# A change to a kernel

A Trainium2 kernel in raw Bass. Each change is traced through the code before it is run; then its result is given, and at the end why.

## The inputs

The reference program's inputs, by name, type and shape:

~~~text
x: float32 [64, 64, 128]
ctx_1024: float32 [64, 64, 128]
g_xattn: float32 [2]
g_ffn: float32 [2]
L0_xattn_Wq: float32 [128, 128]
L0_xattn_Wk: float32 [128, 128]
L0_xattn_Wv: float32 [128, 128]
L0_xattn_Wo: float32 [128, 128]
L0_ffn_ln1_w: float32 [2, 128]
L0_ffn_ln1_b: float32 [2, 128]
L0_ffn_ln2_w: float32 [2, 128]
L0_ffn_ln2_b: float32 [2, 128]
L0_ffn_wq: float32 [2, 128, 128]
L0_ffn_wk: float32 [2, 128, 128]
L0_ffn_wv: float32 [2, 128, 128]
L0_ffn_wo: float32 [2, 128, 128]
L0_ffn_bq: float32 [2, 128]
L0_ffn_bk: float32 [2, 128]
L0_ffn_bv: float32 [2, 128]
L0_ffn_bo: float32 [2, 128]
L0_ffn_gate_w: float32 [2, 128, 8]
L0_ffn_gate_b: float32 [2, 8]
L0_ffn_e_w1: float32 [2, 8, 128, 512]
L0_ffn_e_b1: float32 [2, 8, 512]
L0_ffn_e_w2: float32 [2, 8, 512, 128]
L0_ffn_e_b2: float32 [2, 8, 128]
L1_xattn_Wi_w: float32 [8, 384]
L1_xattn_Wi_b: float32 [8]
L1_xattn_Wf_w: float32 [8, 384]
L1_xattn_Wf_b: float32 [8]
L1_xattn_gn_w: float32 [128]
L1_xattn_gn_b: float32 [128]
L1_ffn_weight_int8: int8 [128, 128]
L1_ffn_weight_scale: float32 [128, 1]
L1_ffn_bias: float32 [128]
~~~

## The kernel

This version passes the check below. Parts that the changes do not touch are left out, as marked.

~~~python
from contextlib import ExitStack
import concourse.bass as bass
from concourse import mybir
P = 128
NSEQ, SEQ, D = 64, 64, 128
TOK = NSEQ * SEQ
NT = TOK // P
SPT = P // SEQ
HEADS, HD = 16, 8
MH, MHD = 8, 16
NE, DFF = 8, 512
CH = DFF // P
BLK = 512
NB = TOK // BLK
SUB = BLK // P
# ... lines 16 to 27 left out
ITEMS = 2 * NSEQ
QUAD = 4
QN = QUAD * SEQ
NQUAD = (ITEMS + (QUAD - 1) * NE) // QUAD
PLACES = QUAD * NQUAD
EPS = 1e-5
# ... lines 34 to 43 left out
AXX = mybir.AxisListType.X
def seen(eng, sem, value):
    if isinstance(value, int) and value <= 0:
        return
    eng.wait_ge(sem, value)
def capped(value, most):
    return min(value, most) if isinstance(value, int) else value
def arrived(t, par, each):
    return (t - par) * (each // 2) + each
def pipeline(eng, steps, n=NT, unroll=4):
    last = max(step[0] for step in steps)
    head = (last + unroll) // unroll * unroll
    def call(step, t, k):
        step[1](t, k % 2, *(k % buffers for buffers in step[2:]))
    for i in range(head):
        for step in steps:
            if i >= step[0]:
                call(step, i - step[0], i - step[0])
    with eng.Fori(head // unroll, n // unroll, 1) as turn:
        i0 = turn * unroll
        for u in range(unroll):
            for step in steps:
                call(step, i0 + (u - step[0]), u - step[0])
    for i in range(n // unroll * unroll, n + last):
        for step in steps:
            if 0 <= i - step[0] < n:
                call(step, i - step[0], i - step[0])
def build(nc, A, out):
    with ExitStack() as ctx:
        def sb(name, shape, dt=F32):
            return ctx.enter_context(nc.sbuf_tensor(name, shape, dt))
# ... lines 75 to 78 left out
        def tile(buf, t):
            return buf[:, bass.ds(t * P, P)]
        x_res = sb("x_res", [P, NT * D])
        inner_all = sb("inner_all", [P, TOK + QN])
        h_all = sb("h_all", [P, TOK + QN])
        inner, h_t = inner_all[:, 0:TOK], h_all[:, 0:TOK]
# ... lines 85 to 98 stand in the diff
        rows = sb("rows", [1, 1024])
        rowb = sb("rowb", [P, 5 * D + 20])
# ... lines 101 to 103 left out
        ident = sb("ident", [P, P])
        identb = sb("identb", [P, P], BF16)
        ones_row = sb("ones_row", [1, P])
# ... lines 107 to 109 left out
        kmask4 = sb("kmask4", [P, 4, SEQ])
# ... lines 111 to 120 left out
        before = sb("before", [NSEQ, NSEQ])
# ... lines 122 to 128 left out
        mean = sb("mean", [P, NT])
# ... lines 130 to 133 left out
        rstd = sb("rstd", [P, NT])
        xn = sb("xn", [P, 2, D])
        xcts = sb("xcts", [P, 2, 2, P])
# ... lines 137 to 143 stand in the diff
        km = kbd[:, :, :, :].rearrange("p b a n -> p b (a n)").rearrange("p b (s h k) -> p b s h k", s=SPT, h=8)
        vst = sb("vst", [P, VBUFS, SPT, HEADS // 2, 2, HD + 1])
        obias = sb("obias", [P, LAYERS, D])
        vbd16 = sb("vbd16", [P, 2, SPT, MH, MHD + 1])
        rowmax = sb("rowmax", [P, 2, HEADS])
        work = sb("work", [P, 2 * CH * BLK])
        wraw = work[:, 2048:2560].rearrange("p (k d) -> p k d", k=4)
        hx = work[:, 0:2 * BLK].rearrange("p (b n) -> p b n", b=2)
        onehot_b = work[:, :].rearrange("p (b j n) -> p b j n", b=4, n=P)
# ... lines 153 to 158 stand in the diff
        shifted = work[:, 0:2048].rearrange("p (b n) -> p b n", b=2)
        probs = work[:, 2048:4096].rearrange("p (b n) -> p b n", b=2)
# ... lines 161 to 163 left out
        probs_t = sb("probs_t", [P, 2, 1024])
        gels = probs_t[:, :, :]
# ... lines 166 to 171 stand in the diff
        first = sb("first", [P, NT])
        best1 = sb("best1", [P, NT])
# ... lines 174 to 206 left out
        row_from = sb("row_from", [P, NTURN], U32)
        xg = sb("xg", [P, XBUFS, D])
# ... lines 209 to 214 stand in the diff
        avec = cw
        maxes = cand
# ... lines 217 to 227 left out
        ps_t = psum("ps_t", 1024)
        ps_o = psum("ps_o", 512)
        ps_x = psum("ps_x", 512)
        ps_a = psum("ps_a", 512)
        ps_v = psum("ps_v", 512)
        x_d = nc.dram_tensor("x_rows", (TOK, D), F32, kind="Internal").ap()
        y_d = nc.dram_tensor("y_rows", (YROWS, D), F32, kind="Internal").ap()
        ps_s3 = ps_s[:, :].rearrange("p (r n) -> p r n", r=2)
        names = """x_loaded weights_loaded b2b_loaded ffn_w_loaded pool_const setup_t setup_copied dve_setup
        bn_done stat_link vare_ready std_ready rstd_ready xn_ready xt_ready xts_ready ctx_used
        scores_begun proj_ready k_ready qk_ready kbd_ready vbd_ready scores_ready max_ready shifted_ready probs_ready
        pt_ready pts_ready yt_ready yts_ready o_ready recip_ready y_ready outp_ready x_updated bias_added
# ... lines 240 to 247 stand in the diff
        S = {n: sem(n) for n in names.split()}
        ctx_loaded = [S["ctx0_loaded"], S["ctx1_loaded"]]
        dup_loaded = [S["dup0_loaded"], S["dup1_loaded"]]
        out_stored = [S["out0_stored"], S["out1_stored"]]
        xg_loaded = [S["xg0_loaded"], S["xg1_loaded"], S["xg2_loaded"], S["xg3_loaded"]]
        y_stored = [S["y0_stored"], S["y1_stored"], S["y2_stored"], S["y3_stored"]]
# ... lines 254 to 261 stand in the diff
        out_v = out.rearrange("(u v s) i d -> u (s i) v d", v=QT, s=SPT)
        CONSTS = []
        block = ctx.enter_context(nc.Block())
        ROUTE_EXP = 12
        ROUTE_COUNTS = ROUTE_EXP + 3
# ... lines 267 to 273 stand in the diff
        def vec(kind, l):
            c = 2 * kind + l
# ... lines 276 to 279 left out
        R_GNW, R_GNB, R_WS, R_B1, R_GB1, R_G, R_GB0 = 0, D, 2 * D, 3 * D, 4 * D, 4 * D + 8, 4 * D + 12
        R_BO, R_GI = 4 * D + 20, 6 * D + 20
# ... lines 282 to 285 left out
        for name, at in row_loads:
# ... lines 287 to 290 left out
            flat = ap.rearrange("a b -> (b a)") if len(ap.shape) == 2 else ap
# ... lines 292 to 311 left out
        def _(sp):
# ... lines 313 to 315 left out
            def ctx_load(base):
                def fn(t, par):
                    seen(sp, S["ctx_used"], base + t - 1)
                    sp.dma_start(ctx_in[:, par, :], ctx_v[bass.ds(t, 1), :, :].rearrange("a p d -> p (a d)")
                                 ).then_inc(ctx_loaded[par], 16)
                return fn
# ... lines 322 to 334 left out
            sp.wait_ge(S["xn_ready"], PRE0 + NT)
            sp.dma_start(x_d.rearrange("(t p) d -> p t d", p=P), h_t.rearrange("p (t d) -> p t d", d=D)
                         ).then_inc(S["xa_stored"], 16)
            def turn_store(t, par, slot_):
                sp.wait_ge(S["turn_y"], t + 1)
                sp.dma_start(y_d[bass.ds(t * TURN, TURN), :], ty[:, slot_, :]).then_inc(y_stored[slot_], 16)
# ... lines 341 to 347 stand in the diff
                sp.dma_start(out_v[bass.ds(t, 1), :, :, :].rearrange("a p v d -> p (a v) d"),
                             o3[:, par, :].rearrange("p (v d) -> p v d", v=QT)
                             ).then_inc(out_stored[par], 16)
            pipeline(sp, [(0, store)], NT // QT)
            for par in range(2):
                sp.wait_ge(out_stored[par], 16 * (NT // QT // 2))
        @block.gpsimd
        def _(pool):
            n = [0]
            def fresh(ins):
                n[0] += 1
                ins.then_inc(S["pool_const"], 1)
                pool.wait_ge(S["pool_const"], n[0])
# ... lines 361 to 379 left out
            def other_constants():
# ... lines 381 to 388 left out
                head_mask(kmask4, 4, MHD, SEQ, 4 * MHD)
                fresh(pool.memset(vmask16[:, :, :], 0.0))
# ... lines 391 to 397 stand in the diff
                        v = vbd16[half * 64:(half + 1) * 64, par, :, :, MHD:MHD + 1].rearrange(
                            "p s (n g) o -> p s n g o", g=2)[:, :, :, 1 - half, :]
# ... lines 400 to 484 left out
            def quad_rows(t, par):
                seen(pool, S["quad_hid"], t - 1)
                for g in range(QUAD):
                    q = pool.value_load(col_of[0:1, bass.ds(QUAD * t + g, 1)], min_val=0, max_val=TOK + QN - SEQ)
                    i = pool.tensor_copy(hs[:, par, g * SEQ:(g + 1) * SEQ], h_all[:, bass.ds(q, SEQ)])
# ... lines 490 to 511 stand in the diff
                pool.tensor_tensor(vbd16[:, par, :, :, 0:MHD].rearrange("p s h d -> p (s h) d"),
                                   ctx_dup[:, par, :, :].rearrange("p s (h d) -> p (s h) d", d=MHD),
                                   vmask16[:, :, :], ALU.mult).then_inc(S["vb16_ready"], 1)
            def adiag_step(t, par):
                seen(pool, S["a_ready"], t - 1)
# ... lines 517 to 534 stand in the diff
                pool.tensor_tensor(o3[:, par, :], o1[:, par, :], x_res[:, bass.ds(t * QW, QW)], ALU.add
                                   ).then_inc(S["o3_ready"], 1)
            pipeline(pool, [(0, finish)], NT // QT)
        @block.scalar
        def _(act):
            for dst, src in small_loads[N_WLOADS // 2:]:
                act.dma_start(dst, src).then_inc(S["weights_loaded"], 16)
            act.dma_start(b2b[:, :, :], A["L0_ffn_e_b2"][0:1, :, :].to_broadcast([P, NE, D])).then_inc(S["b2b_loaded"], 16)
            k = [0]
            def copied(dst, src):
                k[0] += 1
                act.wait_ge(S["setup_t"], k[0])
                nc.scalar.copy(dst, src).then_inc(S["setup_copied"], 1)
            copied(wx[:, :, :].rearrange("p a d -> p (a d)"), ps_s[:, 0:4 * D])
            copied(rowb[:, 512:532], ps_v[:, 0:20])
            act.wait_ge(S["setup_copied"], 2)
# ... lines 551 to 566 stand in the diff
                        i = nc.scalar.activation(xts[:, par, :], ps_x[:, 0:P], ACT.Identity,
                                                 bias=vec(vk + 1, l), scale=vec(vk, l))
                    i.then_inc(S["xts_ready"], 1)
                return fn
            def evac_qkv(base, l):
                def fn(t, par, slot):
                    act.wait_ge(S["proj_ready"], ATT[base] + t + 1)
                    seen(act, S["scores_ready"], ATT[base] + t - 1)
                    dst = kts[:, par, :, :].rearrange("p s k -> p (s k)")
                    if l is None:
                        nc.scalar.copy(dst, ps_a[:, P:2 * P]).then_inc(S["k_ready"], 1)
# ... lines 578 to 580 left out
                    if l is None:
                        nc.scalar.copy(qts[:, par, :], ps_a[:, 0:P]).then_inc(S["qk_ready"], 1)
# ... lines 583 to 585 left out
                    for g in range(2):
                        h_ = slice(64 * g, 64 * g + 64)
# ... lines 588 to 611 left out
            def pre_affine(g):
                act.wait_ge(S["pre_tr"], g + 1)
                seen(act, S["logits_ps"], g - 1)
                nc.scalar.activation(hx[:, g % 2, :], (ps_x, ps_a)[g % 2][:, :], ACT.Identity, bias=vec(3, 0),
                                     scale=vec(2, 0)).then_inc(S["pre_sb"], 1)
# ... lines 617 to 620 left out
            def turn_affine(t, par):
                act.wait_ge(S["turn_tr"], t + 1)
                nc.scalar.activation(txs[:, par, :], (ps_x, ps_a)[par][:, 0:TURN], ACT.Identity, bias=vec(3, 0),
                                     scale=vec(2, 0)).then_inc(S["turn_x"], 1)
# ... lines 625 to 668 left out
            act.wait_ge(S["ffn_w_loaded"], 16 * 4)
# ... lines 670 to 713 stand in the diff
            def unshift(t, par):
# ... lines 715 to 718 left out
            def evac_q8(t, par):
                act.wait_ge(S["q8t_ps"], t + 1)
                seen(act, S["acc8_ready"], t - 1)
                nc.scalar.copy(q8t[:, par, :], q8ps[par]).then_inc(S["q8t_ready"], 1)
            pipeline(act, [(3, evac_q8), (1, unshift)], NT // QT)
        @block.tensor
        def _(pe):
            pe.wait_ge(S["pool_const"], CONSTS[0])
            pe.wait_ge(S["weights_loaded"], 16 * N_WLOADS)
            def mm(o, a, b, start=True, stop=True):
                return nc.tensor.matmul(o, a, b, start=start, stop=stop, skip_group_check=True)
            for k in range(4):
                i = nc.tensor.transpose(ps_s[:, k * D:(k + 1) * D], wraw[:, k, :], ident[:, :])
            i.then_inc(S["setup_t"], 1)
            mm(ps_v[:, 0:20], ones_row[:, :], rows[:, 512:532]).then_inc(S["setup_t"], 1)
# ... lines 734 to 742 stand in the diff
                pe.wait_ge(S["setup_copied"], 4)
# ... lines 744 to 746 left out
                i.then_inc(S["setup_t"], 1)
# ... lines 748 to 754 stand in the diff
                def fn(t, par):
                    pe.wait_ge(S["xn_ready"], nbase + t + 1)
                    nc.tensor.transpose(ps_x[:, 0:P], xn[:, par, :], ident[:, :]).then_inc(S["xt_ready"], 1)
                return fn
            def project(base, l):
                w = (lambda k: wx[:, k, :]) if l is None else (lambda k: wself[:, l, k, :])
                def fn(t, par):
                    pe.wait_ge(S["xts_ready"], TB[base] + t + 1)
# ... lines 763 to 766 left out
                    for s in range(SPT):
                        for g in range(2):
                            at = 2 * P + s * SEQ
# ... lines 770 to 773 left out
            def scores(base, masked):
                def fn(t, par):
                    pe.wait_ge(S["kbd_ready"], ATT[base] + t + 1)
                    seen(pe, S["shifted_ready"], ATT[base] + t)
                    pe.sem_inc(S["scores_begun"], 1)
                    for s in range(SPT if masked else 0):
                        for r in range(2):
                            h_ = slice(64 * r, 64 * r + 64)
                            mm(ps_s3[64 * s:64 * s + 64, r, :], identb[h_, h_],
                               causal[h_, :, :].rearrange("p a b -> p (a b)"), True, False)
                    for s in range(SPT):
                        for r in range(2):
                            h_ = slice(64 * r, 64 * r + 64)
# ... lines 787 to 910 left out
            def quad_second(t, par):
# ... lines 912 to 917 left out
                i.then_inc(S["quad_out"], 1)
            pe.wait_ge(S["tables_ready"], 1)
            pipeline(pe, [(3, quad_second), (1, quad_hidden)], NQUAD, 2)
            pe.wait_ge(S["quad_added"], NQUAD)
            for b in range(NB):
                seen(pe, S["rows_added"], b - 1)
                for k in range(SUB):
# ... lines 925 to 937 stand in the diff
            pe.wait_ge(S["avec_ready"], 1)
            def decay_step(t, par):
                pe.wait_ge(S["adiag_ready"], t + 1)
# ... lines 941 to 943 left out
                mm(a, block_ones[:, :], adiag[:, par, :, :].rearrange("p a b -> p (a b)"), False, True
                   ).then_inc(S["a_ready"], 1)
            def scores16(t, par):
# ... lines 947 to 955 stand in the diff
                seen(pe, S["pts_ready"], ATT["m"] + t - 1)
# ... lines 957 to 959 left out
                i.then_inc(S["pt_ready"], 1)
# ... lines 961 to 972 stand in the diff
            nc.tensor.transpose(ps_a[0:1, 0:P], amax[:, :], ident[:, :]).then_inc(S["amrow_ps"], 1)
            pe.wait_ge(S["scale_ready"], 1)
            mm(ps_v[:, 0:1], ones_row[:, :], am1[:, 0:1]).then_inc(S["scale_ps"], 1)
# ... lines 976 to 990 left out
        def _(dve):
# ... lines 992 to 1000 left out
            def row_stats(k):
                n = [STAT_LINKS * k]
                def link(i):
                    n[0] += 1
                    i.then_inc(S["stat_link"], 1)
                    dve.wait_ge(S["stat_link"], n[0])
# ... lines 1007 to 1014 left out
                V.tensor_scalar(vare[:, :], var[:, :], EPS, None, ALU.add).then_inc(S["vare_ready"], 1)
                assert n[0] == STAT_LINKS * (k + 1)
                dve.wait_ge(S["std_ready"], k + 1)
                V.reciprocal(rstd[:, :], std[:, :]).then_inc(S["rstd_ready"], 1)
# ... lines 1019 to 1025 stand in the diff
                return fn
            def shift_step(base):
                def fn(t, par):
                    dve.wait_ge(S["scores_ready"], ATT[base] + t + 1)
                    s3 = ps_s[:, :].rearrange("p (h k) -> p h k", k=SEQ)
                    V.tensor_reduce(rowmax[:, par, :], s3, AXX, ALU.max).then_inc(S["max_ready"], 1)
                    dve.wait_ge(S["max_ready"], ATT[base] + t + 1)
                    V.tensor_tensor(shifted[:, par, :].rearrange("p (h k) -> p h k", k=SEQ), s3,
                                    rowmax[:, par, :].unsqueeze(2).to_broadcast([P, HEADS, SEQ]), ALU.subtract
                                    ).then_inc(S["shifted_ready"], 1)
                return fn
            def y_step(base):
                def fn(t, par):
                    dve.wait_ge(S["o_ready"], ATT[base] + t + 1)
                    o3_ = ps_o[:, 0:HEADS * (HD + 1)].rearrange("p (h d) -> p h d", h=HEADS)
                    V.reciprocal(recip[:, par, :].unsqueeze(2), o3_[:, :, HD:HD + 1]).then_inc(S["recip_ready"], 1)
                    dve.wait_ge(S["recip_ready"], ATT[base] + t + 1)
# ... lines 1043 to 1069 left out
            def best_two(rows_, n, l):
                k = [ROUTE_AT(l, 0)]
                def link(i):
                    k[0] += 1
                    i.then_inc(S["route_link"], 1)
                    dve.wait_ge(S["route_link"], k[0])
                r = slice(0, rows_)
                lg, c1, c2 = logits[r, 0:n, :], cw[r, 0:n, :], oneh[r, 0:n, :]
                def wide(v):
                    return v[r, 0:n].unsqueeze(2).to_broadcast([rows_, n, NE])
# ... lines 1080 to 1127 left out
                def link(i):
                    k[0] += 1
                    i.then_inc(S["slot_link"], 1)
                    dve.wait_ge(S["slot_link"], k[0])
# ... lines 1132 to 1245 left out
                def link(i):
                    k[0] += 1
                    i.then_inc(S["place_link"], 1)
                    dve.wait_ge(S["place_link"], k[0])
# ... lines 1250 to 1282 left out
            def add_quad(t, par):
                q = [dve.value_load(col_of[0:1, bass.ds(QUAD * t + g, 1)], min_val=0, max_val=TOK + QN - SEQ)
                     for g in range(QUAD)]
                dve.wait_ge(S["quad_out"], t + 1)
# ... lines 1287 to 1293 left out
            dve.wait_ge(S["quad_added"], NQUAD)
            for b in range(NB):
                dve.wait_ge(S["rows_ps"], b + 1)
                c = slice(b * BLK, (b + 1) * BLK)
                V.scalar_tensor_tensor(x_res[:, c], ps_s3[:, b % 2, :], tg[:, 2:3], x_res[:, c], ALU.mult, ALU.add
# ... lines 1299 to 1310 stand in the diff
            V.scalar_tensor_tensor(lsig[:, :, :], gf, 0.0, gtmp[:, :, :], ALU.min, ALU.subtract
                                   ).then_inc(S["gate_link"], 1)
            dve.wait_ge(S["csum_ps"], 1)
            V.tensor_copy(csum[:, :, :].rearrange("p t h -> p (t h)"), ps_v[:, 0:NT * MH]).then_inc(S["gate_link"], 1)
            dve.wait_ge(S["gate_link"], 3)
            V.tensor_tensor(avec[:, :, :], gi, csum[:, :, :], ALU.subtract).then_inc(S["avec_ready"], 1)
# ... lines 1317 to 1329 stand in the diff
                seen(dve, S["pt_ready"], ATT["m"] + t - 1)
# ... lines 1331 to 1337 stand in the diff
                    k[0] += 1
                    i.then_inc(S["gn_link"], 1)
# ... lines 1340 to 1376 stand in the diff
            V.tensor_reduce(xscale[:, 1:2], inner[:, :], AXX, ALU.max).then_inc(S["fin_link"], 1)
            dve.wait_ge(S["fin_link"], 2)
# ... lines 1379 to 1381 left out
            V.tensor_reduce(am1[:, 1:2], amrow[:, :], AXX, ALU.max).then_inc(S["fin_link"], 1)
            dve.wait_ge(S["fin_link"], 3)
            V.tensor_scalar(am1[:, 0:1], am1[:, 1:2], 1.0 / 127.0, EPS, ALU.mult, ALU.max).then_inc(S["scale_ready"], 1)
            dve.wait_ge(S["scale_ps"], 1)
            V.tensor_copy(xscale[:, 0:1], ps_v[:, 0:1]).then_inc(S["fin_link"], 1)
            dve.wait_ge(S["fin_link"], 4)
            V.reciprocal(xscale[:, 1:2], xscale[:, 0:1]).then_inc(S["fin_link"], 1)
# ... lines 1389 to 1426 left out
~~~

## The check

Each version is built for the chip and then run in the instruction-level simulator with its race detector on. The run must end, and the outputs must be finite and agree with the reference within bounds. A version can fail by a data race, a semaphore race, a deadlock, NaN or inf, wrong values, a read of memory that it has not written, or a refusal by the build. The simulator fills memory that was never written with NaN and refuses most reads of bytes that still belong to an earlier tile.

## Change 1, to the kernel above

~~~diff
--- before.py
+++ after.py
@@ -85,14 +85,13 @@
         w12 = sb("w12", [P, 2 * NE * DFF])
         w1 = w12[:, 0:NE * DFF].rearrange("p (e n) -> p e n", e=NE)
         w2 = w12[:, NE * DFF:2 * NE * DFF].rearrange("p (e c d) -> p e c d", e=NE, c=CH)
-        o_all = w12[:, 0:NT * MH * (MHD + 1)].rearrange("p (t h d) -> p t h d", t=NT, h=MH)
         wx = sb("wx", [P, 4, D])
         wself = sb("wself", [P, LAYERS, 4, D])
         gatew = sb("gatew", [P, LAYERS, NE])
         vecs = sb("vecs", [78, D])
         vec_t = sb("vec_t", [P, 78])
         wg_raw = sb("wg_raw", [2 * MH, 3, D])
-        wg_t = sb("wg_t", [P, 3, 2 * MH])
+        wg_t = sb("wg_t", [P, 2, 2 * MH])
         w8 = sb("w8", [P, D // 4], I32)
         w8f = sb("w8f", [P, D])
         w8t = sb("w8t", [P, D], BF16)
@@ -137,7 +136,6 @@
         xts, cts = xcts[:, :, 0, :], xcts[:, :, 1, :]
         ctx_in = sb("ctx_in", [P, 2, D])
         ctx_dup = sb("ctx_dup", [P, 2, SPT, D])
-        qbd = sb("qbd", [P, 2, 2, P])
         qts = sb("qts", [P, 2, P])
         kts = sb("kts", [P, 2, SPT, SEQ])
         kbd = sb("kbd", [P, 2, 8, P])
@@ -153,6 +151,8 @@
         tw1s = work[:, 0:2 * DFF].rearrange("p (b n) -> p b n", b=2)
         tw2s = work[:, 2 * DFF:6 * DFF].rearrange("p (b n) -> p b n", b=4)
         xw = work[:, 0:2 * BLK].rearrange("p (b n) -> p b n", b=2)
+        ctx4 = work[:, 2 * BLK:4 * BLK].rearrange("p (b a d) -> p b a d", b=2, a=SUB)
+        km16 = kbd[:, :, 0:4, :].rearrange("p b a n -> p b (a n)").rearrange("p b (s h k) -> p b s h k", s=SPT, h=4)
         txs = work[:, 6 * DFF:6 * DFF + 2 * TURN].rearrange("p (b n) -> p b n", b=2)
         ty = work[:, 7 * DFF:7 * DFF + XBUFS * D].rearrange("p (b n) -> p b n", b=XBUFS)
         y_first, y_second = h_all[:, 0:TOK], w12[:, 0:TOK]
@@ -166,6 +166,7 @@
         onehot_a = probs_t[:, :, 0:COLS * NTURN].rearrange("p b (j n) -> p b j n", n=NTURN)
         recip = sb("recip", [P, 2, HEADS])
         y = sb("y", [P, 2, D])
+        squares = y
         yts = sb("yts", [P, 2, P])
         logits = sb("logits", [P, NT, NE])
         cand = sb("cand", [P, NT, NE])
@@ -209,6 +210,8 @@
         tb1s = sb("tb1s", [P, XBUFS, CH])
         tb2s = sb("tb2s", [P, XBUFS, D])
         gates = sb("gates", [P, NT, 2 * MH])
+        norm_col = sb("norm_col", [P, NT, MH])
+        head_sum = sb("head_sum", [P, 2, MH])
         gtmp = oneh
         lsig = logits
         csum = sb("csum", [P, NT, MH])
@@ -240,8 +243,8 @@
         pre_tr pre_sb logits_ps logits_sb route_link route_exp mask_ready rank_ps slot_link onehots_ready inv_used rows_known xa_stored turn_tr turn_x turn_w1 turn_w2 turn_hid turn_gelu turn_out turn_y first_added xg0_loaded xg1_loaded xg2_loaded xg3_loaded y0_stored y1_stored y2_stored y3_stored in0_loaded in1_loaded in2_loaded in3_loaded hmean_ready seqlog_ready
         place_ps place_link tables_ready w1s_ready w2s_ready hs_ready quad_hid quad_gelu quad_out quad_added
         rows_ps rows_added
-        gates_ps gates_sb xct_stored gate_link gexp_ready gln_ready
-        csum_ps avec_ready adiag_ready a_ready d_ready ctil_ready qcopy_ready o_stored negmd_ready emd_ready
+        xg_tr cg_tr xg_sb cg_sb gates_ps gates_sb gate_link gexp_ready gln_ready
+        csum_ps avec_ready adiag_ready a_ready d_ready ctil_ready qcopy_ready col_ready sum_ready cent_ready sqsum_ready gained negmd_ready emd_ready
         vb16_ready gn_link square_ready gve_ready gstd_ready fin_link qb_ready amax_ready amrow_ps
         amrow_done scale_ps scale_ready q8_ready q8t_ps q8t_ready acc8_ready o1_ready o3_ready xb_ready
         ctx0_loaded ctx1_loaded dup0_loaded dup1_loaded out0_stored out1_stored """
@@ -254,8 +257,10 @@
         in_loaded = [S["in0_loaded"], S["in1_loaded"], S["in2_loaded"], S["in3_loaded"]]
         CROSS, NORM0, SELF0, PRE0, SELF1, PRE1, MLSTM, NORM1 = (k * NT for k in range(8))
         ATT = {"x": 0, 0: NT, 1: 2 * NT, "m": 3 * NT}
-        TB = {"x": 0, 0: NT, 1: 2 * NT, "m": 3 * NT}
+        TB = {"x": 0, 0: NT, 1: 2 * NT}
         UPD = {"x": 0, 0: NT, 1: 4 * NT, "m": 5 * NT}
+        NCHUNK = 4
+        CHUNK = NT // NCHUNK
         x_v = A["x"].rearrange("(t s) i d -> (s i) t d", s=SPT)
         ctx_v = A["ctx_1024"].rearrange("(t s) i d -> t (s i) d", s=SPT)
         ctxd_v = A["ctx_1024"].rearrange("(t s) i d -> t i s d", s=SPT)
@@ -267,7 +272,6 @@
         ROUTE_LINKS = (ROUTE_EXP + 3, ROUTE_COUNTS + 6)
         STAT_LINKS = 6
         PLACE_TABLES = 14
-        GN_CENTRED = 7
         def ROUTE_AT(l, k):
             return sum(ROUTE_LINKS[:l]) + k
         q8ps = [bank[:, :].bitcast(BF16)[:, 0:QW] for bank in (ps_x, ps_a)]
@@ -341,7 +345,13 @@
             pipeline(sp, [(0, turn_store, XBUFS)], NTURN)
             sp.wait_ge(S["x_updated"], UPD[0] + NT + 2 * NT)
             expert_load(1)
-            pipeline(sp, [(0, ctx_load(NT))])
+            def group_load(g):
+                seen(sp, S["cg_tr"], g - 1)
+                sp.dma_start(ctx4[:, g % 2, :, :], ctx_v[g * SUB:(g + 1) * SUB, :, :].rearrange("a p d -> p a d")
+                             ).then_inc(ctx_loaded[g % 2], 16)
+            sp.wait_ge(S["quad_out"], NQUAD)
+            for g in range(NB):
+                group_load(g)
             pipeline(sp, [(0, dup_load)])
             def store(t, par):
                 sp.wait_ge(S["o3_ready"], t + 1)
@@ -391,7 +401,6 @@
                 v = vmask16[:, :, :].rearrange("p (n g) d -> p n g d", g=2)
                 for half in range(2):
                     fresh(pool.memset(v[half * 64:(half + 1) * 64, :, half, :], 1.0))
-                fresh(pool.memset(qbd[:, :, :, :], 0.0))
                 fresh(pool.memset(vbd16[:, :, :, :, :], 1.0))
                 for half in range(2):
                     for par in range(2):
@@ -490,22 +499,9 @@
                 i.then_inc(S["hs_ready"], 1)
             pool.wait_ge(S["pre_sb"], 2 * NB)
             pipeline(pool, [(0, quad_rows), (1, second_weights)], NQUAD, 2)
-            def store_xct(t, par):
-                pool.wait_ge(S["xts_ready"], TB["m"] + t + 1)
-                for g in range(SPT):
-                    for r in range(2):
-                        to, at = slice(64 * g, 64 * g + 64), slice(64 * r, 64 * r + 64)
-                        pool.tensor_copy(h_t[to, bass.ds(t * P + r * SEQ, SEQ)], xts[at, par, g * SEQ:(g + 1) * SEQ])
-                        i = pool.tensor_copy(inner[to, bass.ds(t * P + r * SEQ, SEQ)],
-                                             cts[at, par, g * SEQ:(g + 1) * SEQ])
-                i.then_inc(S["xct_stored"], 1)
-            def kbd16_step(t, par):
+            def query_copy(t, par):
                 seen(pool, S["scores_ready"], ATT["m"] + t - 1)
-                for r in range(2):
-                    i = pool.tensor_tensor(kbd[:, par, 2 * r:2 * r + 2, :].rearrange("p a (b k) -> p (a b) k", k=SEQ),
-                                           inner[:, bass.ds(t * P + r * SEQ, SEQ)].unsqueeze(1).to_broadcast([P, 4, SEQ]),
-                                           kmask4[:, :, :], ALU.mult)
-                i.then_inc(S["kbd_ready"], 1)
+                pool.tensor_copy(qts[:, par, :], h_t[:, bass.ds(t * P, P)]).then_inc(S["qcopy_ready"], 1)
             def vbd16_step(t, par):
                 pool.wait_ge(dup_loaded[par], arrived(t, par, 32))
                 seen(pool, S["o_ready"], ATT["m"] + t - 1)
@@ -517,18 +513,19 @@
                 pool.tensor_tensor(adiag[:, par, :, :],
                                    avec[:, bass.ds(t, 1), :].rearrange("p a h -> p (a h)").unsqueeze(2).to_broadcast([P, MH, SEQ]),
                                    delta[:, :, :], ALU.mult).then_inc(S["adiag_ready"], 1)
-            pipeline(pool, [(2, store_xct)])
-            pool.wait_ge(S["xct_stored"], NT)
+            def gain(t, par):
+                pool.wait_ge(S["square_ready"], t + 1)
+                pool.tensor_tensor(tile(h_t, t), tile(h_t, t), rowb[:, R_GNW:R_GNW + D], ALU.mult
+                                   ).then_inc(S["gained"], 1)
+            pool.wait_ge(S["xg_sb"], NB)
             pool.wait_ge(S["avec_ready"], 1)
-            pipeline(pool, [(6, vbd16_step), (2, kbd16_step), (0, adiag_step)])
+            pipeline(pool, [(6, vbd16_step), (2, query_copy), (0, adiag_step), (10, gain)])
             x3 = x_res[:, :].rearrange("p (t d) -> p t d", d=D)
-            pool.wait_ge(S["xn_ready"], MLSTM + NT)
-            pool.tensor_tensor(x3, x3, rowb[:, R_GNB:R_GNB + D].unsqueeze(1).to_broadcast([P, NT, D]), ALU.add
-                               ).then_inc(S["xb_ready"], 1)
             pool.wait_ge(S["xn_ready"], NORM1 + NT)
+            pool.wait_ge(S["xb_ready"], NB)
             pool.tensor_tensor(x3, x3, rowb[:, R_B1:R_B1 + D].unsqueeze(1).to_broadcast([P, NT, D]), ALU.add
                                ).then_inc(S["xb_ready"], 1)
-            pool.wait_ge(S["xb_ready"], 2)
+            pool.wait_ge(S["xb_ready"], NB + 1)
             def finish(t, par):
                 pool.wait_ge(S["o1_ready"], t + 1)
                 seen(pool, out_stored[par], arrived(t, par, 16) - 16)
@@ -551,16 +548,13 @@
             nc.scalar.activation(tg[:, :], rowb[:, R_G:R_G + 4], ACT.Tanh).then_inc(S["setup_copied"], 1)
             def late_setup():
                 copied(vec_t[:, :], ps_t[:, 0:78])
-                copied(wg_t[:, :, :].rearrange("p a d -> p (a d)"), ps_o[:, 0:48])
+                copied(wg_t[:, :, :].rearrange("p a d -> p (a d)"), ps_o[:, 0:32])
                 copied(rowb[:, 0:512], ps_a[:, 0:512])
                 copied(w8t[:, :], ps_x[:, 0:P])
                 copied(obias[:, :, :].rearrange("p l d -> p (l d)"), ps_t[:, 0:2 * D])
             def evac_t(base, l, vk, both):
                 def fn(t, par):
                     act.wait_ge(S["xt_ready"], TB[base] + t + 1)
-                    if base == "m":
-                        seen(act, S["gates_ps"], t - 1)
-                        seen(act, S["xct_stored"], t - 1)
                     if vk is None:
                         i = nc.scalar.copy(xcts[:, par, :, :].rearrange("p a k -> p (a k)"), ps_x[:, 0:2 * P])
                     else:
@@ -670,44 +664,43 @@
             act.wait_ge(S["tables_ready"], 1)
             pipeline(act, [(2, quad_gelu), (0, first_weights)], NQUAD, 2)
             row_std(6)
-            pipeline(act, [(1, evac_t("m", None, None, True))])
+            for g in range(NB):
+                act.wait_ge(S["cg_tr"], g + 1)
+                nc.scalar.copy(inner[:, g * BLK:(g + 1) * BLK], (ps_o, ps_v)[g % 2][:, :]).then_inc(S["cg_sb"], 1)
+                act.wait_ge(S["xg_tr"], g + 1)
+                nc.scalar.copy(h_t[:, g * BLK:(g + 1) * BLK], (ps_x, ps_a)[g % 2][:, :]).then_inc(S["xg_sb"], 1)
             act.wait_ge(S["gate_link"], 1)
             nc.scalar.activation(gtmp[:, :, :], gtmp[:, :, :], ACT.Exp).then_inc(S["gexp_ready"], 1)
             act.wait_ge(S["gexp_ready"], 1)
             nc.scalar.activation(gtmp[:, :, :], gtmp[:, :, :], ACT.Ln, bias=1.0).then_inc(S["gln_ready"], 1)
-            def query_copy(t, par):
-                if isinstance(t, int) and t == 0:
-                    act.wait_ge(S["xct_stored"], NT)
+            def keys(t, par):
                 seen(act, S["scores_ready"], ATT["m"] + t - 1)
-                for g in range(SPT):
-                    rows_ = slice(64 * g, 64 * g + 64)
-                    i = nc.scalar.copy(qbd[rows_, par, :, SEQ * g:SEQ * g + SEQ],
-                                       h_t[rows_, bass.ds(t * P, P)].rearrange("p (r k) -> p r k", r=2))
-                i.then_inc(S["qcopy_ready"], 1)
+                for h in range(4):
+                    i = nc.scalar.activation(km16[:, par, :, h, :], inner[:, bass.ds(t * P, P)].rearrange("p (s k) -> p s k", s=SPT),
+                                             ACT.Copy, scale=kmask4[:, h, 0:1])
+                i.then_inc(S["kbd_ready"], 1)
             def decay_exp(t, par):
                 act.wait_ge(S["shifted_ready"], ATT["m"] + t + 1)
                 seen(act, S["ctil_ready"], t - 1)
                 nc.scalar.activation(probs[:, par, 0:512], shifted[:, par, 0:512], ACT.Exp).then_inc(S["d_ready"], 1)
             def evac_ctil(t, par):
                 act.wait_ge(S["pt_ready"], ATT["m"] + t + 1)
-                seen(act, S["o_ready"], ATT["m"] + t - 1)
                 nc.scalar.copy(probs_t[:, par, 0:512], (ps_a, ps_x)[par][:, :]).then_inc(S["pts_ready"], 1)
-            def store_o(t, par):
+            def copy_col(t, par):
                 act.wait_ge(S["o_ready"], ATT["m"] + t + 1)
-                bank = (ps_o, ps_v)[par]
-                for s_ in range(SPT):
-                    r_ = slice(64 * s_, 64 * s_ + 64)
-                    at = s_ * MH * (MHD + 1)
-                    i = nc.scalar.copy(w12[r_, bass.ds(t * (MH * (MHD + 1)), MH * (MHD + 1))],
-                                       bank[r_, at:at + MH * (MHD + 1)])
-                i.then_inc(S["o_stored"], 1)
-            pipeline(act, [(8, store_o), (6, evac_ctil), (3, decay_exp), (2, query_copy)])
+                o = (ps_o, ps_v)[par][:, 0:MH * (MHD + 1)].rearrange("p (h d) -> p h d", h=MH)
+                nc.scalar.copy(norm_col[:, bass.ds(t, 1), :].rearrange("p a h -> p (a h)").unsqueeze(2), o[:, :, MHD:MHD + 1]
+                               ).then_inc(S["col_ready"], 1)
+            def square(t, par):
+                act.wait_ge(S["cent_ready"], t + 1)
+                seen(act, S["sqsum_ready"], t - 1)
+                nc.scalar.activation(squares[:, par, :], tile(h_t, t), ACT.Square).then_inc(S["square_ready"], 1)
+            act.wait_ge(S["cg_sb"], NB)
+            pipeline(act, [(8, copy_col), (9, square), (6, evac_ctil), (3, decay_exp), (2, keys)])
             act.wait_ge(S["negmd_ready"], 1)
             nc.scalar.activation(csum[:, :, :], csum[:, :, :], ACT.Exp, scale=-1.0).then_inc(S["emd_ready"], 1)
-            act.wait_ge(S["gn_link"], GN_CENTRED)
-            nc.scalar.activation(inner[:, :], h_t[:, :], ACT.Square).then_inc(S["square_ready"], 1)
             act.wait_ge(S["gve_ready"], 1)
-            nc.scalar.activation(gtmp[:, :, :], lsig[:, :, :], ACT.Sqrt).then_inc(S["gstd_ready"], 1)
+            nc.scalar.activation(gtmp[:, :, :], lsig[:, :, :], ACT.Sqrt, scale=1.0 / MHD).then_inc(S["gstd_ready"], 1)
             row_std(7)
             act.wait_ge(S["amrow_ps"], 1)
             nc.scalar.copy(amrow[:, :], ps_a[0:1, 0:P]).then_inc(S["amrow_done"], 1)
@@ -734,9 +727,9 @@
             pe.wait_ge(S["setup_copied"], 2)
             def late_setup():
                 nc.tensor.transpose(ps_t[:, 0:78], vecs[:, :], ident[0:78, 0:78]).then_inc(S["setup_t"], 1)
-                for k in range(3):
-                    i = nc.tensor.transpose(ps_o[:, k * 16:(k + 1) * 16], wg_raw[:, k, :], ident[0:16, 0:16])
-                i.then_inc(S["setup_t"], 1)
+                mm(ps_o[:, 0:16], wg_raw[:, 0, :], ident[0:16, 0:16])
+                mm(ps_o[:, 16:32], wg_raw[:, 1, :], ident[0:16, 0:16], True, False)
+                mm(ps_o[:, 16:32], wg_raw[:, 2, :], ident[0:16, 0:16], False, True).then_inc(S["setup_t"], 1)
                 mm(ps_a[:, 0:512], ones_row[:, :], rows[:, 0:512]).then_inc(S["setup_t"], 1)
                 pe.wait_ge(S["dve_setup"], 1)
                 nc.tensor.transpose(ps_x[:, 0:P], w8f[:, :], ident[:, :]).then_inc(S["setup_t"], 1)
@@ -748,7 +741,7 @@
                 pe.wait_ge(S["setup_copied"], 8)
             def ctx_transpose(base):
                 def fn(t, par):
-                    pe.wait_ge(ctx_loaded[par], (8 * NT if base == "m" else 0) + arrived(t, par, 16))
+                    pe.wait_ge(ctx_loaded[par], arrived(t, par, 16))
                     nc.tensor.transpose(ps_x[:, P:2 * P], ctx_in[:, par, :], ident[:, :]).then_inc(S["ctx_used"], 1)
                 return fn
             def transposes(base, nbase):
@@ -925,13 +918,35 @@
                     c = (b * SUB + k) * P
                     i = nc.tensor.transpose(ps_s3[:, b % 2, k * P:(k + 1) * P], inner[:, c:c + P], ident[:, :])
                 i.then_inc(S["rows_ps"], 1)
-            def gates_step(t, par):
-                pe.wait_ge(S["xts_ready"], TB["m"] + t + 1)
-                seen(pe, S["gates_sb"], t)
-                for k, a in enumerate((xts, cts, cts)):
-                    mm(ps_a[:, 0:16], a[:, par, :], wg_t[:, k, :], k == 0, False)
-                mm(ps_a[:, 0:16], ones_row[:, :], rows[:, R_GI:R_GI + 16], False, True).then_inc(S["gates_ps"], 1)
-            pipeline(pe, [(2, gates_step), (1, ctx_transpose("m")), (1, transposes("m", MLSTM))])
+            def context_group(g):
+                pe.wait_ge(ctx_loaded[g % 2], 8 * NT + 16 * (g // 2 + 1))
+                seen(pe, S["cg_sb"], g - 1)
+                for q in range(SUB):
+                    i = nc.tensor.transpose((ps_o, ps_v)[g % 2][:, q * P:(q + 1) * P], ctx4[:, g % 2, q, :], ident[:, :])
+                i.then_inc(S["cg_tr"], 1)
+            def x_group(g):
+                pe.wait_ge(S["xn_ready"], MLSTM + (g + 1) * SUB)
+                seen(pe, S["xg_sb"], g - 1)
+                for q in range(SUB):
+                    i = nc.tensor.transpose((ps_x, ps_a)[g % 2][:, q * P:(q + 1) * P], xw[:, g % 2, q * P:(q + 1) * P],
+                                            ident[:, :])
+                i.then_inc(S["xg_tr"], 1)
+            def gates_group(g):
+                pe.wait_ge(S["cg_sb"], g + 1)
+                pe.wait_ge(S["xg_sb"], g + 1)
+                for t in range(g * SUB, (g + 1) * SUB):
+                    mm(ps_t[:, t * 16:(t + 1) * 16], tile(inner, t), wg_t[:, 1, :], False, False)
+                    i = mm(ps_t[:, t * 16:(t + 1) * 16], tile(h_t, t), wg_t[:, 0, :], False, True)
+                return i
+            mm(ps_t[:, 0:NT * 16].rearrange("p (t n) -> p t n", n=16), ones_row[:, :],
+               rows[:, R_GI:R_GI + 16].unsqueeze(1).to_broadcast([1, NT, 16]), True, False)
+            for g in range(NB + 1):
+                if g < NB:
+                    context_group(g)
+                    x_group(g)
+                if g:
+                    i = gates_group(g - 1)
+            i.then_inc(S["gates_ps"], 1)
             pe.wait_ge(S["gate_link"], 2)
             mm(ps_v[:, 0:NT * MH], block_tri[:, :], lsig[:, :, :].rearrange("p t h -> p (t h)")
                ).then_inc(S["csum_ps"], 1)
@@ -947,9 +962,12 @@
                 pe.wait_ge(S["qcopy_ready"], t + 1)
                 pe.wait_ge(S["kbd_ready"], ATT["m"] + t + 1)
                 seen(pe, S["ctil_ready"], t)
-                for r_ in range(2):
-                    i = mm(ps_s3[:, r_, 0:4 * SEQ], qbd[:, par, r_, :],
-                           kbd[:, par, 2 * r_:2 * r_ + 2, :].rearrange("p a k -> p (a k)"))
+                pe.sem_inc(S["scores_begun"], 1)
+                for s in range(SPT):
+                    for r in range(2):
+                        h_ = slice(64 * r, 64 * r + 64)
+                        i = mm(ps_s3[64 * s:64 * s + 64, r, 0:4 * SEQ], qts[h_, par, s * SEQ:(s + 1) * SEQ],
+                               km16[h_, par, s, :, :].rearrange("p h k -> p (h k)"))
                 i.then_inc(S["scores_ready"], 1)
             def transpose_ctil(t, par):
                 pe.wait_ge(S["ctil_ready"], t + 1)
@@ -961,12 +979,13 @@
             def weigh16(t, par):
                 pe.wait_ge(S["pts_ready"], ATT["m"] + t + 1)
                 pe.wait_ge(S["vb16_ready"], t + 1)
-                seen(pe, S["o_stored"], t - 1)
-                o = (ps_o, ps_v)[par][:, 0:SPT * MH * (MHD + 1)].rearrange("p (s n) -> p s n", s=SPT)
+                seen(pe, S["cent_ready"], t - 1)
                 for j in range(MH // 2):
                     a = 2 * j * (MHD + 1)
-                    i = mm(o[:, :, a:a + 2 * (MHD + 1)], probs_t[:, par, j * P:(j + 1) * P],
-                           vbd16[:, par, :, 2 * j:2 * j + 2, :].rearrange("p s h d -> p s (h d)"))
+                    for s in range(SPT):
+                        i = mm((ps_o, ps_v)[par][64 * s:64 * s + 64, a:a + 2 * (MHD + 1)],
+                               probs_t[:, par, j * P + s * SEQ:j * P + (s + 1) * SEQ],
+                               vbd16[:, par, s, 2 * j:2 * j + 2, :].rearrange("p h d -> p (h d)"))
                 i.then_inc(S["o_ready"], 1)
             pipeline(pe, [(7, weigh16), (5, transpose_ctil), (1, decay_step), (3, scores16)])
             pe.wait_ge(S["amax_ready"], 1)
@@ -1019,7 +1038,7 @@
                 dve.wait_ge(S["rstd_ready"], k + 1)
             def norm_step(src, base, tb):
                 def fn(t, par):
-                    if tb == "m" or isinstance(t, int):
+                    if isinstance(t, int):
                         seen(dve, S["xt_ready"], TB[tb] + t - 1)
                     V.tensor_scalar(xn[:, par, :], tile(src, t), mean[:, bass.ds(t, 1)], rstd[:, bass.ds(t, 1)],
                                     ALU.subtract, ALU.mult).then_inc(S["xn_ready"], 1)
@@ -1299,12 +1318,27 @@
                                        ).then_inc(S["rows_added"], 1)
             dve.wait_ge(S["rows_added"], NB)
             pipeline(dve, [(0, sums_step(x_res))], unroll=8)
-            def gates_copy(t, par):
-                dve.wait_ge(S["gates_ps"], t + 1)
-                V.tensor_copy(gates[:, bass.ds(t, 1), :], ps_a[:, 0:16].unsqueeze(1)).then_inc(S["gates_sb"], 1)
+            def m_norm(g):
+                if g >= 2:
+                    dve.wait_ge(S["xg_tr"], g - 1)
+                for q in range(SUB):
+                    t = g * SUB + q
+                    V.tensor_scalar(xw[:, g % 2, q * P:(q + 1) * P], tile(x_res, t), mean[:, t:t + 1], rstd[:, t:t + 1],
+                                    ALU.subtract, ALU.mult).then_inc(S["xn_ready"], 1)
+            def m_bias(g):
+                dve.wait_ge(S["xn_ready"], MLSTM + (g + 1) * SUB)
+                xg3 = x_res[:, g * BLK:(g + 1) * BLK].rearrange("p (t d) -> p t d", d=D)
+                V.tensor_tensor(xg3, xg3, rowb[:, R_GNB:R_GNB + D].unsqueeze(1).to_broadcast([P, SUB, D]), ALU.add
+                                ).then_inc(S["xb_ready"], 1)
             row_stats(MLSTM // NT)
-            pipeline(dve, [(0, norm_step(x_res, MLSTM, "m")), (2, gates_copy)])
-            dve.wait_ge(S["gates_sb"], NT)
+            for g in range(NB + 1):
+                if g < NB:
+                    m_norm(g)
+                if g:
+                    m_bias(g - 1)
+            dve.wait_ge(S["gates_ps"], 1)
+            V.tensor_copy(gates[:, :, :].rearrange("p t n -> p (t n)"), ps_t[:, 0:NT * 16]).then_inc(S["gates_sb"], 1)
+            dve.wait_ge(S["gates_sb"], 1)
             gi, gf = gates[:, :, 0:MH], gates[:, :, MH:2 * MH]
             V.scalar_tensor_tensor(gtmp[:, :, :], gf, -1.0, gf, ALU.mult, ALU.min).then_inc(S["gate_link"], 1)
             dve.wait_ge(S["gln_ready"], 1)
@@ -1317,13 +1351,13 @@
             def decay_shift(t, par):
                 dve.wait_ge(S["a_ready"], t + 1)
                 a3 = ps_t[:, par * 512:(par + 1) * 512].rearrange("p (h k) -> p h k", k=SEQ)
-                V.tensor_reduce(rowmax[:, par, 0:MH], a3, AXX, ALU.max).then_inc(S["max_ready"], 1)
+                V.tensor_reduce(maxes[:, bass.ds(t, 1), :].rearrange("p a h -> p (a h)"), a3, AXX, ALU.max
+                                ).then_inc(S["max_ready"], 1)
                 dve.wait_ge(S["max_ready"], ATT["m"] + t + 1)
                 seen(dve, S["d_ready"], t - 1)
-                V.tensor_copy(maxes[:, bass.ds(t, 1), :], rowmax[:, par:par + 1, 0:MH])
                 V.tensor_tensor(shifted[:, par, 0:512].rearrange("p (h k) -> p h k", k=SEQ), a3,
-                                rowmax[:, par, 0:MH].unsqueeze(2).to_broadcast([P, MH, SEQ]), ALU.subtract
-                                ).then_inc(S["shifted_ready"], 1)
+                                maxes[:, bass.ds(t, 1), :].rearrange("p a h -> p (a h)").unsqueeze(2).to_broadcast([P, MH, SEQ]),
+                                ALU.subtract).then_inc(S["shifted_ready"], 1)
             def ctil_step(t, par):
                 dve.wait_ge(S["d_ready"], t + 1)
                 dve.wait_ge(S["scores_ready"], ATT["m"] + t + 1)
@@ -1331,7 +1365,20 @@
                 V.tensor_tensor(ctil[:, par, :].rearrange("p (r n) -> p r n", r=2), ps_s3[:, :, 0:4 * SEQ],
                                 probs[:, par, 0:512].rearrange("p (r n) -> p r n", r=2), ALU.mult
                                 ).then_inc(S["ctil_ready"], 1)
-            pipeline(dve, [(4, ctil_step), (2, decay_shift)])
+            def centre(t, par):
+                dve.wait_ge(S["col_ready"], t + 1)
+                o = (ps_o, ps_v)[par][:, 0:MH * (MHD + 1)].rearrange("p (h d) -> p h d", h=MH)
+                V.tensor_reduce(head_sum[:, par, :], o[:, :, 0:MHD], AXX, ALU.add).then_inc(S["sum_ready"], 1)
+                dve.wait_ge(S["sum_ready"], t + 1)
+                V.scalar_tensor_tensor(tile(h_t, t).rearrange("p (h d) -> p h d", h=MH),
+                                       head_sum[:, par, :].unsqueeze(2).to_broadcast([P, MH, MHD]), -1.0 / MHD,
+                                       o[:, :, 0:MHD], ALU.mult, ALU.add).then_inc(S["cent_ready"], 1)
+            def square_sum(t, par):
+                dve.wait_ge(S["square_ready"], t + 1)
+                V.tensor_reduce(lsig[:, bass.ds(t, 1), :].rearrange("p a h -> p (a h)"),
+                                squares[:, par, :].rearrange("p (h d) -> p h d", h=MH), AXX, ALU.add
+                                ).then_inc(S["sqsum_ready"], 1)
+            pipeline(dve, [(4, ctil_step), (2, decay_shift), (8, centre), (10, square_sum)])
             def head_norms():
                 k = [0]
                 def link(i):
@@ -1340,37 +1387,32 @@
                     dve.wait_ge(S["gn_link"], k[0])
                 def flat(a):
                     return a[:, :, :].rearrange("p t h -> p (t h)")
-                def wide(a):
-                    return flat(a).unsqueeze(2).to_broadcast([P, NT * MH, MHD])
-                y3 = h_t[:, :].rearrange("p (n d) -> p n d", d=MHD)
                 dve.wait_ge(S["shifted_ready"], ATT["m"] + NT)
                 V.tensor_tensor(csum[:, :, :], csum[:, :, :], maxes[:, :, :], ALU.add).then_inc(S["negmd_ready"], 1)
-                dve.wait_ge(S["o_stored"], NT)
-                o3d = w12[:, 0:NT * MH * (MHD + 1)].rearrange("p (n d) -> p n d", d=MHD + 1)
-                link(V.tensor_scalar(flat(avec).unsqueeze(2), o3d[:, :, MHD:MHD + 1], 0.25, None, ALU.mult))
-                link(V.scalar_tensor_tensor(flat(avec), flat(avec), -1.0, flat(avec), ALU.mult, ALU.max))
+                dve.wait_ge(S["col_ready"], NT)
+                col = flat(norm_col)
+                link(V.tensor_scalar(col, col, 0.25, None, ALU.mult))
+                link(V.scalar_tensor_tensor(col, col, -1.0, col, ALU.mult, ALU.max))
                 dve.wait_ge(S["emd_ready"], 1)
-                link(V.tensor_tensor(flat(avec), flat(avec), flat(csum), ALU.max))
-                link(V.tensor_scalar(flat(avec), flat(avec), 1e-6, 4.0, ALU.add, ALU.mult))
-                link(V.reciprocal(flat(maxes), flat(avec)))
-                link(V.tensor_tensor(y3, o3d[:, :, 0:MHD], wide(maxes), ALU.mult))
-                V.tensor_reduce(flat(lsig), y3, AXX, ALU.add).then_inc(S["gate_link"], 1)
-                dve.wait_ge(S["gate_link"], 4)
-                link(V.scalar_tensor_tensor(y3, wide(lsig), -1.0 / MHD, y3, ALU.mult, ALU.add))
-                assert k[0] == GN_CENTRED
-                dve.wait_ge(S["square_ready"], 1)
-                link(V.tensor_reduce(flat(lsig), inner[:, :].rearrange("p (n d) -> p n d", d=MHD), AXX, ALU.add))
-                V.tensor_scalar(flat(lsig), flat(lsig), 1.0 / MHD, EPS, ALU.mult, ALU.add).then_inc(S["gve_ready"], 1)
+                link(V.tensor_tensor(col, col, flat(csum), ALU.max))
+                link(V.tensor_scalar(col, col, 1e-6, 4.0, ALU.add, ALU.mult))
+                link(V.tensor_tensor(col, col, col, ALU.mult))
+                dve.wait_ge(S["sqsum_ready"], NT)
+                V.scalar_tensor_tensor(flat(lsig), col, EPS * MHD, flat(lsig), ALU.mult, ALU.add
+                                       ).then_inc(S["gve_ready"], 1)
                 dve.wait_ge(S["gstd_ready"], 1)
                 link(V.reciprocal(flat(gtmp), flat(gtmp)))
-                link(V.tensor_tensor(y3, y3, wide(gtmp), ALU.mult))
-                yt = h_t[:, :].rearrange("p (t d) -> p t d", d=D)
-                x3 = x_res[:, :].rearrange("p (t d) -> p t d", d=D)
-                link(V.tensor_tensor(yt, yt, rowb[:, R_GNW:R_GNW + D].unsqueeze(1).to_broadcast([P, NT, D]), ALU.mult))
-                dve.wait_ge(S["xb_ready"], 1)
-                V.tensor_tensor(x3, x3, yt, ALU.add).then_inc(S["x_updated"], 1)
+                dve.wait_ge(S["gained"], NT)
+                dve.wait_ge(S["xb_ready"], NB)
+                w = CHUNK * D
+                for q in range(NCHUNK):
+                    y3 = h_t[:, q * w:(q + 1) * w].rearrange("p (n d) -> p n d", d=MHD)
+                    link(V.tensor_tensor(y3, y3, gtmp[:, q * CHUNK:(q + 1) * CHUNK, :].rearrange("p t h -> p (t h)").unsqueeze(2)
+                                         .to_broadcast([P, CHUNK * MH, MHD]), ALU.mult))
+                    V.tensor_tensor(x_res[:, q * w:(q + 1) * w], x_res[:, q * w:(q + 1) * w], h_t[:, q * w:(q + 1) * w], ALU.add
+                                    ).then_inc(S["x_updated"], 1)
             head_norms()
-            dve.wait_ge(S["x_updated"], UPD["m"] + 1)
+            dve.wait_ge(S["x_updated"], UPD["m"] + NCHUNK)
             pipeline(dve, [(0, sums_step(x_res))], unroll=8)
             plain_norm(x_res, inner, NORM1, False)
             V.tensor_reduce(xscale[:, 0:1], inner[:, :], AXX, ALU.min).then_inc(S["fin_link"], 1)
~~~

### Trace

1. Hunks in order.
- Buffers: `o_all` and `qbd` go, `wg_t` shrinks to 2 blocks. New are `norm_col`, `head_sum`, aliases `ctx4` (work 1024:2048), `km16` (kbd blocks 0:4), `squares = y`.
- Semaphores: nine added, `xct_stored` and `o_stored` dropped; `TB["m"]` dropped.
- SP: per-tile context loads become 8 group loads.
- Pool: `store_xct`, `kbd16_step` and the first bias add go; `query_copy` and `gain` arrive.
- ScalarE: group evacuations, `keys`, `copy_col`, `square`; `store_o` and a wait in `evac_ctil` go.
- TensorE: `late_setup` sums two gate blocks; grouped transposes and gates; split `scores16` and `weigh16`.
- VectorE: `m_norm`, `m_bias`, one gates copy, `centre`, `square_sum`, shorter `head_norms`.

2. Gate weights. Blocks 1 and 2 both multiplied `cts`, so their sum in `ps_o[:, 16:32]` is equivalent. Flags run True, then False, and nothing intervenes in that bank. The copy takes 32 columns into 2*16. `setup_t` still gains one for this part, so later counts stand.

3. Context loads. Each `ctx_loaded[par]` took 16 loads of 16 = 256 = `8 * NT` in the cross phase. Group 0 waits 272, group 2 waits 288, group 7 waits 256 + 64 = 320. Group 2 is issued after `cg_tr` >= 1, hence after load 0 landed, so one semaphore never has two loads in flight. Could the load overwrite work 1024:2048 still in use? `sp.wait_ge(S["quad_out"], NQUAD)` follows the quad phase's second matmuls; `xw` is 0:1024, disjoint.

4. Group banks. `context_group(g)` writes (ps_o, ps_v)[g % 2] after `cg_sb` >= g - 1, so for g = 2 copy 0 is done; for g = 7 copies through 5 are. `x_group` has the same distance on ps_x/ps_a. VectorE waits `xg_tr` >= g - 1 before rewriting `xw`. ScalarE overwrites `inner` after `cg_tr`, while TensorE earlier read `inner` in the row transposes. The Trainium skill's TensorE page states that matmuls complete in program order, so `cg_tr` covers those reads. No cycle appears: group g needs its context load, copies of g - 2 and normals of g.

5. Gates. The bias matmul covers 32*16 = 512 columns, one bank, with start; `R_GI` = 788, ending at 804 of 1024. All 64 later matmuls use start False. Could another start clear this bank meanwhile? Interleaved transposes hit ps_o, ps_v, ps_x and ps_a only. The Trainium skill's PSUM page limits the clearing to the written bank, so bias, context and x terms add. `gates_ps` fires on the last matmul.

6. Layout. `h_t` now holds x transposed and `inner` the context transposed. `query_copy` takes `h_t`; `keys` takes `inner` masked by `kmask4[:, h, 0:1]`. Shapes: [P, 2, 64] in and out. Scores: for s and r, 64 rows of K, output `ps_s3[64s:64s+64, r, 0:256]`, head 4r + h. Do two row tiles share a bank? r = 0 goes to bank 0 and r = 1 to bank 1, so no. `ctil` sees the same (r, h, k) order as `probs`. The builder's treatment of Copy with a pointer scale is not printed; the skill's ScalarE page permits scale as a per-partition pointer.

7. `weigh16`. Columns j*128 + s*64 of `probs_t` are the 64 queries of s; out [64, 34], K = 128. a runs 0, 34, 68, 102, ending at 136. Each matmul is complete alone, so repeated starts clear bits but lose no sum.

8. The removed `o_ready` wait in `evac_ctil`: can copy t overwrite `probs_t[par]` while matmul t - 2 reads it? In turn i, ScalarE first runs `copy_col(i - 8)`, which waits `o_ready` >= ATT + i - 7; then `evac_ctil(i - 6)` needs ATT + t - 1 = ATT + i - 7. At i = 8, t = 2 needs 1 and gets 1; in the tail the same holds. `copy_col` closes it.

9. Bank reuse by `weigh16`: `cent_ready` >= t - 1 means centre t - 2 ended, and centre waits `col_ready`, so both readers are done. ScalarE's column read precedes VectorE's read of that bank.

10. Deadlock by turns, head = 12, loop trips 3 to 7, tail 32 to 41. Centre(i - 8) on VectorE needs `copy_col(i - 8)` in ScalarE's turn i, which comes first there and needs weigh16(i - 8) of TensorE's turn i - 1. `square(i - 9)` needs centre(i - 9), turn i - 1, and `sqsum_ready` of i - 11. `square_sum(i - 10)` and `gain(i - 10)` need square of turn i - 1. `scores16(i - 3)` needs ctil(i - 4) of VectorE's turn i, its first step, fed only by turn i - 1. Every chain goes backward.

11. `h_t` tile t: centre writes it after `query_copy(t)` was consumed (qcopy, scores, ctil, pts, o, col). Square reads after `cent_ready`; gain rewrites in place after `square_ready`; final scaling waits `gained` = 32. `squares[par]` is reread before square t + 2 by `sqsum_ready`. `kbd[0]` at t = 0: `keys` waits `scores_ready` 95, the 31st tile of the previous attention, its last even one.

12. Mathematics. Old: c/col divided by sqrt(mean(c²)/col² + EPS). New: c divided by sqrt((sum c² + 16*EPS*col²)/16). Equal for positive col, which the 1e-6 and max secure. The gain commutes with this per-head scale. Gate buffers: `lsig` is refilled after csum was taken, and `gtmp` only after `gve_ready`.

13. Bias and counts. `m_bias(g)` waits its own group's normals; `xb_ready` reaches 8 from VectorE. Pool adds the ninth only after NORM1 normals, which follow `head_norms`, so the wait for 8 has one source. `x_updated` gains 4, and the wait is `UPD["m"] + NCHUNK`. Chunks: 8 tiles, 1024 columns, 64 heads of 16; 4 cover 32 tiles.

14. Operands. `gain` and `query_copy` on Pool touch SBUF only. `centre` has one PSUM input. Space falls: 2 KiB of `qbd` leaves, about 1.1 KiB arrives.

15. The riskiest new access is `evac_ctil` overwriting `probs_t` without its own wait, closed by `copy_col` earlier in the same turn. Residual doubt rests on left-out lines and on the Copy activation with pointer scale. The forecast is a pass.

Verdict before the run: it passes the check (chance of passing: 80 in 100).

### Result

The version passed the check. It also gave the right result on a Trainium2 chip.

## Why change 1 passed

A near version failed with a data race:

~~~text
PsumBankConflict: PSUM bank conflict (core 0): DVE READ(ps_o) and the earlier Activation READ(ps_o) both use PSUM bank 4, partitions 0-31, and nothing orders them: the earlier instruction is Activation instruction #1454 and engine DVE is only synchronized with Activation instructions through #1449.
Prior Instruction I-2962 : ACT TensorCopy wait:S[o_ready]>=97 out=[dt.float32@norm_col_set:[[256, 128], [1, 8]]] in=[dt.float32@ps_o_set+16:[[512, 128], [17, 8]]]  update:S[col_ready]++1
[cut]
~~~

From that version to this one:

~~~diff
--- before.py
+++ after.py
@@ -1367,9 +1367,8 @@
                                 ).then_inc(S["ctil_ready"], 1)
             def centre(t, par):
-                dve.wait_ge(S["o_ready"], ATT["m"] + t + 1)
+                dve.wait_ge(S["col_ready"], t + 1)
                 o = (ps_o, ps_v)[par][:, 0:MH * (MHD + 1)].rearrange("p (h d) -> p h d", h=MH)
                 V.tensor_reduce(head_sum[:, par, :], o[:, :, 0:MHD], AXX, ALU.add).then_inc(S["sum_ready"], 1)
                 dve.wait_ge(S["sum_ready"], t + 1)
-                dve.wait_ge(S["col_ready"], t + 1)
                 V.scalar_tensor_tensor(tile(h_t, t).rearrange("p (h d) -> p h d", h=MH),
                                        head_sum[:, par, :].unsqueeze(2).to_broadcast([P, MH, MHD]), -1.0 / MHD,
~~~

The easiest place to break is the pair of PSUM readers that `weigh16` now feeds directly. `copy_col` on ScalarE takes the normaliser column from `(ps_o, ps_v)[par]`, and `centre` on VectorE reads the other columns of the same bank twice. Both become possible at the same `o_ready` value. What keeps them apart is the first line of `centre`, `dve.wait_ge(S["col_ready"], t + 1)`, which stands ahead of the `tensor_reduce`; `copy_col` itself raises `col_ready`.

The near version opened `centre` with the `o_ready` wait and put the `col_ready` wait after the reduce. The message reports a VectorE read of `ps_o` and ScalarE I-2962, waiting `o_ready` >= 97 (tile 0) and raising `col_ready`, in bank 4 with nothing ordering them. The VectorE instruction is not named; likely it is the `tensor_reduce`, the only read of `o` ahead of that wait.

The rule comes from the message and the skill's PSUM page: two engines in one bank and quadrant conflict, reads against reads and disjoint columns included. Before the next write, `seen(pe, S["cent_ready"], t - 1)` covers both readers, since `centre` follows `copy_col`. The near version on a chip: not run.

The trace in hindsight. Step 9 decided it: "centre waits `col_ready`, so both readers are done", with the ScalarE read put before the VectorE read of that bank. Step 15 ranked `evac_ctil` as riskiest instead; its order through `copy_col` recounts correctly.

Step 10 is false in "head = 12, loop trips 3 to 7, tail 32 to 41" as a statement for all engines. It holds for VectorE and Pool. ScalarE has the same head and trips with tail 32 to 40; TensorE has head 8, trips 2 to 7, tail 32 to 38. The backward chains still hold.

The result settles the doubt about a Copy activation with a per-partition scale. Step 3 rested partly on left-out quad lines.

To carry over. When a change lets two engines read one PSUM bank straight after the same matmul, check that the second engine waits for the first engine's read before its own first access to that bank, even if both only read and the columns are disjoint.
